# A change to a kernel

A Trainium2 kernel in raw Bass. Each change is traced through the code before it is run; then its result is given, and at the end why.

## The inputs

From the reference program:

~~~python
kernel_name = 'mk_flamingo_gated_d2_seqx_r8_3856e9'
~~~

The reference program's inputs, by name, type and shape:

~~~text
x: float32 [4, 256, 256]
ctx_512: float32 [4, 256, 64]
mask_SxS2_bk1: bool [256, 256]
mask_BxS2_bf0: bool [4, 256]
g_xattn: float32 [2]
g_ffn: float32 [2]
L0_xattn_Wq: float32 [64, 64]
L0_xattn_bq: float32 [64]
L0_xattn_Wk: float32 [64, 64]
L0_xattn_bk: float32 [64]
L0_ffn_router_w: float32 [8, 256]
L0_ffn_shared_gate: float32 [176, 256]
L0_ffn_shared_up: float32 [176, 256]
L0_ffn_shared_down: float32 [256, 176]
L0_ffn_w_gate: float32 [8, 176, 256]
L0_ffn_w_up: float32 [8, 176, 256]
L0_ffn_w_down: float32 [8, 256, 176]
L1_xattn_Wq: float32 [2048, 256]
L1_xattn_w_kc_q: float32 [16, 128, 192]
L1_xattn_w_kc_kv: float32 [16, 128, 64]
L1_xattn_W_qr: float32 [16, 192, 64]
L1_xattn_W_kr: float32 [16, 64, 64]
L1_xattn_Wo: float32 [256, 2048]
L1_ffn_Wr: float32 [256, 8]
L1_ffn_Wg: float32 [8, 256, 256]
L1_ffn_Wu: float32 [8, 256, 256]
L1_ffn_Wd: float32 [8, 256, 256]
~~~

## The kernel

This version passes the check below. Parts that the changes do not touch are left out, as marked.

~~~python
from contextlib import ExitStack
import numpy as np
import concourse.bass as bass
from concourse import mybir
ALU = mybir.AluOpType
ACT = mybir.ActivationFunctionType
F32 = mybir.dt.float32
F32R = mybir.dt.float32r
BF16 = mybir.dt.bfloat16
U8 = mybir.dt.uint8
U32 = mybir.dt.uint32
I32 = mybir.dt.int32
AX = mybir.AxisListType
P = 128
B, S, H = 4, 256, 256
T = S // P
HC = H // P
DC = 64
NE = 8
I0 = 176
J0 = NE * I0 // P
NH = 16
NP = NH // 2
KD, CQ, R = 128, 192, 64
# ... lines 25 to 36 left out
def take(stage, n=1):
    while n != 0:
        if next(stage, "over") == "over":
            assert n is None
            return
        n = n and n - 1
def spread(a, n, b, m):
    for _, s in sorted([((i + 0.5) / n, 0) for i in range(n)] + [((i + 0.5) / m, 1) for i in range(m)]):
# ... lines 45 to 68 stand in the diff
            take(before)
# ... lines 70 to 93 left out
    before, a, heads, w, p, t = a, attn1(B - 1), [ffn1_head(b) for b in range(B)], weights(), plan(), tiles()
# ... lines 95 to 119 left out
    for _ in range(3):
# ... lines 121 to 132 left out
def expert_pieces():
    out = []
    for e in range(NE):
        lo, hi = e * I0, (e + 1) * I0
# ... lines 137 to 140 left out
def flamingo(nc, d, out):
    ctx = ExitStack()
    with ctx:
        def sb(name, shape, dt=F32):
            return ctx.enter_context(nc.sbuf_tensor(name, shape, dt))
        def sem(name):
            return ctx.enter_context(nc.semaphore(name))
        ident = sb("ident", [P, P])
        ident_b = sb("ident_b", [P, P], BF16)
        sel = sb("sel", [P, NH * P], F32R)
# ... lines 151 to 156 left out
        bq0 = sb("bq0", [DC, 1])
        bk0 = sb("bk0", [DC, 1])
        SG = 2 * I0 + NE
        wr1 = sb("wr1", [P, HC, NE])
# ... lines 161 to 167 stand in the diff
        veps = sb("veps", [P, B, T])
# ... lines 169 to 175 stand in the diff
        lgm = sb("lgm", [P, T, NE])
# ... lines 177 to 185 left out
        kv = sb("kv", [P, B * T, DC + 1])
        Kh = sb("Kh", [P, B * S], F32R)
        Kl = sb("Kl", [P, B * S], F32R)
        negm = sb("negm", [P, T, NH])
        negmT = sb("negmT", [P, S], F32R)
        f_d = sb("fold_d", [P, T * H])
# ... lines 192 to 194 left out
        cx = f3A[:, 0:512].rearrange("p (n c) -> p n c", n=B * T)
        cos = f3A[:, 512:640].rearrange("p (t c) -> p t c", t=T)
        sin = f3A[:, 640:768].rearrange("p (t c) -> p t c", t=T)
        accs = f3A[:, 768:1280]
# ... lines 199 to 204 left out
        first = sb("first", [P, 2, NE])
# ... lines 206 to 219 left out
        ranked = sb("ranked", [P, NS * T, 2, NE])
# ... lines 221 to 234 stand in the diff
        NXIN = 4
# ... lines 236 to 238 left out
        def passing(name, shape, dt=F32):
            return layer1.enter_context(nc.sbuf_tensor(name, shape, dt))
# ... lines 241 to 244 left out
        Mq = passing("Mq", [P, 2, HC, NH * DC], F32R)
        w_sgu = passing("w_sgu", [P, HC, SG])
        w_sd = passing("w_sd", [P, 2, H])
        NW, ND = HC * NE * I0, len(PIECES) * H
        late = passing("late", [P, 2 * NW + ND], BF16)
        wg0, wu0 = (late[:, n * NW:(n + 1) * NW].rearrange("p (c n) -> p c n", c=HC) for n in range(2))
        wd0 = late[:, 2 * NW:].rearrange("p (n h) -> p n h", h=H)
        late32 = late[:, :].bitcast(F32)
        mask_add = late32[:, NW:NW + 2048].rearrange("p (n t s) -> p n t s", n=B, t=T)
# ... lines 254 to 263 left out
        cxT = early[0:DC, 0:1024]
        qkT = early[0:DC, 1024:2048].rearrange("p (n a s) -> p n a s", n=2, a=2)
        mask_u8 = early[:, 2048:2048 + 384].bitcast(U8)
        mask_s = mask_u8[:, 0:512].rearrange("p (t s) -> p t s", t=T)
        mask_k = mask_u8[:, 512:1536].rearrange("p (b s) -> p b s", b=B)
# ... lines 269 to 280 stand in the diff
        gv = sb("gv", [P, 2, H])
# ... lines 282 to 296 left out
        bank = [ctx.enter_context(nc.psum_tensor(f"bank{i}", [P, 512], F32)) for i in range(8)]
        def rows(bk):
# ... lines 299 to 306 stand in the diff
        ld_ga = [sem(f"ld_ga_{n}") for n in range(NGA)]
        zeroed = sem("zeroed")
        stored_a = sem("stored_a")
        scattered = sem("scattered")
        y_out = [sem(f"y_out_{n}") for n in range(2)]
        stored = sem("stored")
        S_ = {}
        for n in ("neg_half_set mask_f mask_sum var_eps rstd_ready "
                  "rope_step kT_ready k_hi k_split stats_done fx_ready f0_ready f2_ready f3_ready zero_set perm_set qk_sb qk_ready s0_ready "
# ... lines 316 to 322 stand in the diff
            S_[n] = sem(n)
        cnt = {}
        def done(ins, name, k=1):
            cnt[name] = cnt.get(name, 0) + k
            ins.then_inc(S_[name], k)
        def own(eng, name):
            eng.wait_ge(S_[name], cnt[name])
        def loaded(eng, *names):
            for n in names:
                eng.wait_ge(ld[n], n_ld[n])
        block = ctx.enter_context(nc.Block())
        def load(eng, dst, src, name):
            n_ld[name] += 16
            eng.dma_start(dst, src).then_inc(ld[name], 16)
        FILLS0 = J0 + NE
        def wait_fill0(pe, b, i):
            n = b * FILLS0 + i - 2
            if n >= 0:
                pb, k = divmod(n, FILLS0)
                if k < J0:
                    pe.wait_ge(S_["gu_sb"], pb * J0 + k + 1)
                else:
                    pe.wait_ge(S_["de_sb"], pb * NE + k - J0 + 1)
# ... lines 346 to 377 left out
        def ctx_left(eng, n):
# ... lines 379 to 384 stand in the diff
            return bank[i % 2]
# ... lines 386 to 393 left out
        def w1_free(eng, e):
            if e < 5:
                eng.wait_ge(S_["w_used"], 8 * B)
# ... lines 397 to 407 left out
        def _(sp):
# ... lines 409 to 414 left out
            for b in range(B):
# ... lines 416 to 442 stand in the diff
            load(sp, starts[:], d["starts"], "sort")
            load(sp, first[:], d["first"], "sort")
            sp.wait_ge(S_["zero_set"], 1)
            sp.dma_start(xs.rearrange("(n p) h -> p n h", p=P), zero[:, None, :].to_broadcast([P, SORTED, H])).then_inc(zeroed, 16)
# ... lines 447 to 482 left out
        def _(pool):
# ... lines 484 to 486 left out
            load(pool, mask_k.rearrange("p b k -> p (b k)"), d["mask_k"].to_broadcast([P, B * S]), "mask")
            done(pool.memset(neg_half[:], -0.5), "neg_half_set")
# ... lines 489 to 494 stand in the diff
            done(pool.tensor_scalar(veps[:], mv[:, :, :, 1], EPS, None, ALU.add), "var_eps")
            own(pool, "var_eps")
            done(pool.tensor_tensor(rstd[:].rearrange("p b t -> p (b t)"), veps[:].rearrange("p b t -> p (b t)"),
                                    neg_half[:], ALU.pow), "rstd_ready")
# ... lines 499 to 506 stand in the diff
                own(pool, "rstd_ready")
                done(pool.tensor_scalar(veps[:, b], mv[:, b, :, 1], EPS, None, ALU.add), "var_eps")
# ... lines 509 to 525 left out
            def gather():
                for par in range(2):
                    pool.wait_ge(y_out[par], 16 * ((SORTED + 1 - par) // 2))
# ... lines 529 to 539 left out
            def store(b):
                pool.wait_ge(S_["acc_ready"], 2 * T * (b + 1))
# ... lines 542 to 547 stand in the diff
                cv, rv, kvv = (w.rearrange("p (b t) c -> p b t c", b=B) for w in (cx, rot, kv[:]))
                done(pool.memset(kv[:, :, DC:DC + 1], 1.0), "rope_step")
                done(pool.tensor_tensor(rv[:, :, :, 0:h2], cv[:, :, :, h2:DC], tab(sin, 0, h2), ALU.mult), "rope_step")
                done(pool.tensor_tensor(rv[:, :, :, h2:DC], cv[:, :, :, 0:h2], tab(sin, h2, h2), ALU.mult), "rope_step")
# ... lines 552 to 562 stand in the diff
                if b:
                    own(pool, "cT_lo")
                own(pool, "rstd_ready")
                for n in range(4):
                    pool.wait_ge(S_["q_full"], 4 * b + n + 1)
                    for par in range(2):
# ... lines 569 to 571 left out
                        lo = slice(DC * (1 - par), DC * (1 - par) + DC)
# ... lines 573 to 579 left out
            for n, b in enumerate(LN_ORDER):
                if n in X2 and b:
# ... lines 582 to 595 stand in the diff
                    done(pool.tensor_copy(perm_c[:], xin[:, 0].rearrange("p (a s) -> p a s", a=2)), "perm_set")
# ... lines 597 to 610 left out
                if n == B - 2:
                    pool.wait_ge(S_["s0_masked"], 2 * B)
# ... lines 613 to 615 left out
        def _(act):
            def attn0():
# ... lines 618 to 621 left out
                for b in range(B):
                    act.wait_ge(S_["max0"], b + 1)
# ... lines 624 to 642 stand in the diff
                done(act.activation(flat(fT[:, 0]), bank[0][:], ACT.Copy), "fT0_sb")
# ... lines 644 to 651 left out
                done(act.activation(el[:], lgm[:], ACT.Exp), "router_exp")
                yield
# ... lines 654 to 659 stand in the diff
                if b == 0:
# ... lines 661 to 663 left out
                if b >= 1:
                    act.wait_ge(S_["he_ready"], J0 * b)
                for j in range(J0):
                    act.wait_ge(S_["gu_ready"], b * J0 + j + 1)
# ... lines 668 to 674 left out
                for n in range(8):
                    m = 8 * b + n
                    act.wait_ge(S_["d_ready"], m + 1)
                    if m >= 2:
                        act.wait_ge(S_["cde_ready"], 2 * (m - 1))
# ... lines 680 to 684 left out
            def keys():
                yield
# ... lines 687 to 726 stand in the diff
                act.wait_ge(S_["fT2_ready"], b + 1)
# ... lines 728 to 731 left out
                for n in range(4):
# ... lines 733 to 735 left out
                    for par in range(2):
                        half = slice(DC * par, DC * par + DC)
                        done(act.activation(flat(Qs[half, par, 2 * n:2 * n + 2]), bank1(b, FILL_Q + n)[half, :], ACT.Copy), "q_hi")
                    if b < B - 1:
                        done(act.activation(wait_full(act, b, n), bank1(b, FILL_Q + n)[:], ACT.Copy), "q_full")
# ... lines 741 to 743 left out
                act.wait_ge(S_["mT_ready"], b + 1)
# ... lines 745 to 751 stand in the diff
                        act.wait_ge(S_["sT_ready"], n + 1)
# ... lines 753 to 755 left out
                    if h >= 7 and (h - 7) % 4 == 0:
# ... lines 757 to 761 left out
                        if b < B - 1:
                            done(act.activation(wait_full(act, b, 4 + k), bank_c(b)[:], ACT.Copy), "cT_full")
# ... lines 764 to 767 left out
            def ffn1_head(b):
# ... lines 769 to 772 left out
                else:
                    act.wait_ge(S_["w_used"], 8 * B)
# ... lines 775 to 826 left out
        def _(pe):
            def transpose_f(bk, rows_f, ready):
                for c in range(HC):
                    for t in range(T):
                        ins = pe.transpose(bk[:, c * S + t * P:c * S + (t + 1) * P], rows_f[:, t, c * P:(c + 1) * P], ident[:])
                done(ins, ready)
# ... lines 833 to 842 stand in the diff
                    if b + 1 < B:
                        project(b + 1)
                    pe.wait_ge(S_["qk_sb"], 2 * (b + 1))
# ... lines 846 to 852 stand in the diff
                yield
            def ffn0(b):
                yield
# ... lines 856 to 862 stand in the diff
# ... lines 863 to 865 left out
# ... lines 866 to 872 stand in the diff
# ... lines 873 to 883 left out
                for t in range(T):
                    ins = pe.transpose(bank[0][0:I0 - P, S + t * P:S + (t + 1) * P], hs[:, t, P:I0], ident[:])
                done(ins, "hsT_ready")
# ... lines 887 to 896 stand in the diff
# ... lines 897 to 899 left out
                def weigh(n):
# ... lines 901 to 905 left out
                    pe.wait_ge(S_["cde_ready"], 2 * (m + 1))
# ... lines 907 to 911 left out
                pe.wait_ge(S_["act_const"], 4)
                pe.wait_ge(S_["hsT_sb"], 2 * (b + 1))
                pe.wait_ge(S_["he_ready"], J0 * (b + 1))
                for n in range(8):
                    t, q = n // 4, n % 4
                    bk = wait_fill0(pe, b, J0 + n)
# ... lines 918 to 930 left out
# ... lines 931 to 983 stand in the diff
            def output(b, t, pr):
                if (t, pr) == (0, 0):
                    pe.wait_ge(S_["cT_lo"], 4 * (b + 1))
                    pe.wait_ge(S_["ctx_ready"], NP * (b + 1))
# ... lines 988 to 992 left out
            def attn1(b):
                kb = slice(b * S, (b + 1) * S)
# ... lines 995 to 1003 stand in the diff
                pe.wait_ge(S_["f2_lo"], b + 1)
                for n in range(4):
                    bk = wait_fill1(pe, b, FILL_Q + n)
                    for j in range(2):
                        pr = 2 * n + j
# ... lines 1009 to 1014 left out
                for h in range(NH):
                    par, pr = h % 2, h // 2
                    bk = wait_fill1(pe, b, FILL_S + h)
                    pe.wait_ge(S_["q_split"], 8 * b + 2 * (pr // 2 + 1))
# ... lines 1019 to 1027 left out
                if b:
                    pe.wait_ge(S_["ctx_ready"], NP * b)
# ... lines 1030 to 1033 left out
                def scores_T(h):
                    par, pr = h % 2, h // 2
# ... lines 1036 to 1062 left out
                def turn_ctx(k):
                    pe.wait_ge(S_["ctx_ready"], NP * b + 2 * k + 2)
# ... lines 1065 to 1072 left out
                    for j in range(2):
                        for t in range(T):
                            pr = 2 * k + j
# ... lines 1076 to 1092 left out
            def ffn1_head(b):
# ... lines 1094 to 1101 left out
                else:
                    pe.wait_ge(S_["ctx_ready"], NP * B)
# ... lines 1104 to 1133 left out
            def tiles():
                more = []
                def turn_x(i):
# ... lines 1137 to 1139 left out
                    elif i == 1:
                        pe.wait_ge(S_["de_sb"], NE * B)
# ... lines 1142 to 1146 left out
                def read_table():
                    pe.wait_ge(S_["table_ready"], 1)
                    _, vs = nc.values_load_multi_w_load_instructions(
# ... lines 1150 to 1162 left out
                def gate_up(i):
# ... lines 1164 to 1168 left out
                    if i == 0:
                        pe.wait_ge(S_["de_sb"], NE * B)
                    elif i == 1:
                        pe.wait_ge(S_["y_sum"], B)
# ... lines 1173 to 1215 left out
        def _(dve):
# ... lines 1217 to 1225 left out
            def ln_apply(b, rows_f, sig):
                for t in range(T):
                    done(dve.tensor_scalar(rows_f[:, t], x[:, b, t], mv[:, b, t, 0:1], rstd[:, b, t:t + 1],
                                           ALU.subtract, ALU.mult), sig)
# ... lines 1230 to 1236 left out
            def attn0():
                def qk(b):
# ... lines 1239 to 1260 stand in the diff
                    dve.wait_ge(S_["act_const"], 1)
                    done(dve.reciprocal(small[:, k, 2], small[:, k, 1]), "attn0_step")
# ... lines 1263 to 1348 left out
            def ffn0(b):
# ... lines 1350 to 1355 left out
                if b:
                    dve.wait_ge(S_["gu_ready"], J0 * b)
# ... lines 1358 to 1371 left out
                for j in range(J0):
                    dve.wait_ge(S_["eg_ready"], J0 * b + j + 1)
                    with nc.allow_low_precision(reason="the reference rounds each step of this sigmoid to bfloat16"):
                        done(dve.reciprocal(eg[:, j], eg[:, j]), "e1")
                    if b and j == 0:
                        dve.wait_ge(S_["d_ready"], NE * b)
# ... lines 1378 to 1385 left out
                for n in range(8):
# ... lines 1387 to 1389 left out
                    dve.wait_ge(S_["de_sb"], m + 1)
                    if m >= 2:
                        dve.wait_ge(S_["w_used"], m - 1)
# ... lines 1393 to 1397 left out
                dve.wait_ge(S_["w_used"], 8 * (b + 1))
                done(dve.tensor_tensor(f[:, 0], rows(bank[3]), f[:, 0], ALU.add), "y_sum")
# ... lines 1400 to 1404 left out
            def keys():
                yield
# ... lines 1407 to 1417 stand in the diff
                done(dve.scalar_tensor_tensor(x[:, b], rows(bank[4]), tgate[:, 1:2], x[:, b], ALU.mult, ALU.add), "x3_ready")
                own(dve, "x3_ready")
                later_norm(b)
            def attn1(b):
# ... lines 1422 to 1428 left out
                for n in range(4):
# ... lines 1430 to 1432 left out
                    for par in range(2 if b == B - 1 else 0):
                        hi = slice(DC * par, DC * par + DC)
                        lo = slice(DC * (1 - par), DC * (1 - par) + DC)
# ... lines 1436 to 1454 left out
                for h in range(NH + 4):
                    if h >= 3 and h % 2 and h <= NH + 1:
                        pr = (h - 3) // 2
                        m = NP * b + pr
                        dve.wait_ge(S_["pv_ready"], 2 * (m + 1))
# ... lines 1460 to 1466 stand in the diff
                        done(dve.tensor_tensor(ctxn[:, :, 2 * pr:2 * pr + 2].rearrange("p t a d -> p a t d"), o[:, :, :, 0:DC],
                                               rden[:, m % 2, :, :, None].to_broadcast([P, 2, T, DC]), ALU.mult), "ctx_ready")
# ... lines 1469 to 1535 left out
            def tiles():
# ... lines 1537 to 1541 left out
                def add(n):
# ... lines 1543 to 1599 left out
def down_pieces(w_down):
    rows = w_down.transpose(0, 2, 1).reshape(J0, P, H)
    out = np.zeros((len(PIECES), P, H), w_down.dtype)
    for n, (_, j, lo, hi) in enumerate(PIECES):
        out[n, lo:hi] = rows[j, lo:hi]
    return out
def kernel(**inputs):
# ... lines 1607 to 1610 left out
    arrays = {
# ... lines 1612 to 1616 left out
        "sgT": i["L0_ffn_shared_gate"].T, "suT": i["L0_ffn_shared_up"].T, "rwT": i["L0_ffn_router_w"].T,
# ... lines 1618 to 1629 stand in the diff
        "first": np.broadcast_to(P * np.stack([np.arange(NE, dtype=np.float32), NE - 1 - np.arange(NE, dtype=np.float32)]), (P, 2, NE)),
# ... lines 1631 to 1639 left out
~~~

## The check

Each version is built for the chip and then run in the instruction-level simulator with its race detector on. The run must end, and the outputs must be finite and agree with the reference within bounds. A version can fail by a data race, a semaphore race, a deadlock, NaN or inf, wrong values, a read of memory that it has not written, or a refusal by the build. The simulator fills memory that was never written with NaN and refuses most reads of bytes that still belong to an earlier tile. The race detector takes semaphore waits and drains, with what follows from them, as order. Queue order serves between TensorE's matmuls and transposes, except in the row-tile case below; on another engine it does not order a compute instruction's write after an earlier compute instruction's read, whatever the distance. It also counts as data races, when nothing orders them, two engines on one PSUM bank and 32-partition quadrant, reads included; two matmuls from different row tiles of one tiling mode into one bank and quadrant; and two Pool instructions in which different Q7 cores both read or both write the same 16 partitions, the cores being counted from each operand's start partition. A wait on an engine's compute instruction covers its earlier compute instructions. Most reads of SBUF or PSUM bytes last written under another tensor's name are refused, padding included.

## Change 1, to the kernel above

~~~diff
--- before.py
+++ after.py
@@ -45,24 +45,23 @@
         take((a, b)[s])
 def run_all(attn0, fold, keys, ffn0, attn1, ffn1_head, weights, plan, tiles):
     scores, fo, f, ks, a = attn0(), fold(), ffn0(0), keys(), None
+    take(scores, 2)
+    take(f)
     take(scores)
-    take(fo)
-    take(scores, 2)
+    take(f)
     take(fo)
     take(scores)
     take(f)
-    take(fo)
-    take(ks, 2)
     take(scores)
     take(f)
+    take(fo)
+    take(f)
+    take(fo)
+    spread(f, J0 + 1, fo, 6)
+    take(fo, 2)
     take(ks, None)
-    take(fo)
-    take(f, 3)
-    for n in (3, 3, 2, 2):
-        take(f, n)
-        take(fo)
-    spread(f, J0 + 1 - 10, fo, 4)
-    take(f, NE + 2)
+    spread(f, NE + 2, fo, 4)
+    take(fo, None)
     for b in range(B - 1):
         before, a = a, attn1(b)
         if before:
@@ -161,7 +160,8 @@
         Go = sb("Go", [P, 2, NP, H], F32R)
         probs = sb("probs", [P, 3 * T * S])
         pT = probs[:, :].rearrange("p (n t s) -> p n t s", n=3, t=T)
-        a_kkv = probs[:, 0:NH * DC].rearrange("p (h d) -> p h d", h=NH)
+        ea_s = [probs[:, n * 512:(n + 1) * 512] for n in range(2)]
+        eb_s = [probs[:, 1024 + n * H:1024 + (n + 1) * H] for n in range(2)]
         x = sb("x", [P, B, T, H])
         stats = sb("stats", [P, T, 6])
         mv = sb("mv", [P, B, T, 2])
@@ -169,7 +169,6 @@
         rstd = sb("rstd", [P, B, T])
         f = sb("f", [P, 2, T, H])
         fT = sb("fT", [P, 2, HC, S])
-        sc = fT[:].rearrange("p n c s -> p n (c s)").rearrange("p n (t s) -> p n t s", t=T)
         fTb = sb("fTb", [P, HC, S], BF16)
         small = sb("small", [P, 2, 4, T])
         lg = sb("lg", [P, T, NE])
@@ -221,14 +220,17 @@
         owner = sb("owner", [1, MORE])
         w_at = sb("w_at", [1, 16], I32)
         fold_space = ExitStack()
-        big = fold_space.enter_context(nc.sbuf_tensor("big", [P, 3 * NH * H], F32))
-        a_wq = big[:, 0:4096].rearrange("p (h c) -> p h c", h=NH)
-        a_wo = big[:, 4096:8192].rearrange("p (h c) -> p h c", h=NH)
-        a_kq0 = big[:, 8192:10240].rearrange("p (h k) -> p h k", h=NH)
-        a_kq1 = big[0:R, 10240:12288].rearrange("p (h k) -> p h k", h=NH)
-        mid = fold_space.enter_context(nc.sbuf_tensor("mid", [P, NH // 2 * (CQ + DC)], F32))
-        a_qr = [mid[R * g:R * g + R, 0:NH // 2 * CQ].rearrange("p (h q) -> p h q", h=NH // 2) for g in range(2)]
-        a_kr = [mid[R * g:R * g + R, NH // 2 * CQ:NH // 2 * (CQ + DC)].rearrange("p (h q) -> p h q", h=NH // 2) for g in range(2)]
+        def folding(name, shape):
+            return fold_space.enter_context(nc.sbuf_tensor(name, shape, F32))
+        w_q = folding("w_q", [P, NH, H])
+        w_o = folding("w_o", [P, NH, H])
+        w_kq = folding("w_kq", [P, NH, CQ])
+        w_qra = folding("w_qra", [P, NH, R])
+        w_qrb = folding("w_qrb", [P, NP, R])
+        w_kr = folding("w_kr", [P, NP, DC])
+        w_kv = folding("w_kv", [P, NH, DC])
+        f_s = folding("f_s", [P, 2, H])
+        mt_s = folding("mt_s", [P, 2, H])
         fold_space.close()
         NWIN = 4
         w_in = sb("w_in", [P, NWIN, IC * H])
@@ -269,12 +271,10 @@
         ex = passing("ex", [P, 2, T, S])
         egh = passing("egh", [P, 2 * J0 * S], BF16)
         egh32 = egh[:, :].bitcast(F32)
-        fold_t = accs
-        fold_c0, fold_d = probs[:, 1024:1536], f_d[:, :]
-        fold_c1 = [egh32[0:R, NH * P:NH * P + 512], ex[0:R, 0].rearrange("p t s -> p (t s)")]
         eg, he = (egh[:, n * J0 * S:(n + 1) * J0 * S].rearrange("p (j s) -> p j s", j=J0) for n in range(2))
-        sel32 = egh32[:, 0:NH * P]
         rot = accs.rearrange("p (n c) -> p n c", n=B * T)
+        sc = [accs.rearrange("p (t s) -> p t s", t=T), fT[:, 1].rearrange("p c s -> p (c s)").rearrange("p (t s) -> p t s", t=T)]
+        values0 = [f_d[:, :].rearrange("p (t h) -> p t h", t=T), f[:, 1]]
         layer1.close()
         f3s = sb("f3s", [P, 2, HC * S], F32R)
         gt = sb("gt", [P, 2, H])
@@ -299,8 +299,8 @@
             return bk[:].rearrange("p (t h) -> p t h", t=T)
         def flat(ap):
             return ap.rearrange("p a b -> p (a b)")
-        ld = {n: sem("ld_" + n) for n in ("ident", "sel", "x", "cx", "attn0", "mask", "shared", "wg0", "wu0", "wd0",
-                                          "qr_kr", "kq", "wq", "kkv_wo", "ffn1", "sort")}
+        ld = {n: sem("ld_" + n) for n in ("ident", "x", "cx", "attn0", "mask", "shared", "wg0", "wu0", "wd0",
+                                          "qr_kr", "kq_0", "kq_1", "wq_0", "wq_1", "kkv_wo", "ffn1", "sort")}
         n_ld = {n: 0 for n in ld}
         ld_w1 = [sem(f"ld_w1_{n}") for n in range(NWIN)]
         ld_xin = [sem(f"ld_xin_{n}") for n in range(NXIN)]
@@ -316,7 +316,7 @@
                   "s0_masked max0 exp0 attn0_step x1_ready x2_ready x3_ready half_set w1_hi w1_lo "
                   "fT0_ready fT2_ready fT3_ready fT0_sb f2_hi f2_lo q_full cT_full fT3_sb fTb_ready su_ready gu_ready gu_sb eg_exp eg_ready e1 he_ready "
                   "router_step router_sb router_exp th_ready hs_ready hsT_ready hsT_sb "
-                  "d_ready de_sb cde_ready w_used y_sum c_ready d_fold m_fold g_fold c_sb dfold_sb m_sb g_sb m_lo g_lo act_const "
+                  "d_ready de_sb cde_ready w_used y_sum e_fold ea_sb eb_sb f_fold f_sb mt_fold mt_sb m_fold m_hi m_lo g_fold g_hi g_lo act_const "
                   "q_ready q_hi q_split s_ready m_ready mT_ready mT_sb sT_ready p_ready pv_ready ctx_ready pv_step "
                   "cT_ready cT_hi cT_lo o_ready r1_ready chosen_ready rank_ready plan_step slots_ready table_ready wk_ready "
                   "xT_ready xT_hi xT_lo f3_hi f3_lo comb_ready gu1_ready t1_ready v1_ready h1_ready hT1_ready hT1_hi hT1_lo d1_ready y_sb acc_ready sum_ready").split():
@@ -379,6 +379,16 @@
             eng.wait_ge(S_["cT_full" if n <= 4 * (B - 1) else "cT_lo"], n)
         def bank_v(b, pr):
             return bank[(7, 4)[pr % 2 if b < B - 1 else 0]]
+        def bank_s0(b):
+            return bank[(2, 7)[b % 2]]
+        def bank_ea(s):
+            return bank[(4, 7)[s % 2]]
+        def bank_k(n):
+            return bank[(4, 7)[n]]
+        def fold_out():
+            return bank[6][:, H:2 * H].rearrange("p (c k) -> p c k", c=HC)
+        def m_of(part, pr):
+            return Mq[:, part, :, pr * P:(pr + 1) * P]
         def bank_c(b):
             return bank[0 if b < B - 1 else 4]
         def bank_x(i):
@@ -416,27 +426,27 @@
                 load(sp, x[:, b], xv[:, b], "x")
             load(sp, ident[:], d["ident"], "ident")
             load(sp, ids[:], d["ids"].to_broadcast([P, NE]), "ident")
-            for g in range(2):
-                load(sp, a_qr[g], d["qrT"][8 * g:8 * g + 8].rearrange("h r q -> r h q"), "qr_kr")
-                load(sp, a_kr[g], d["krT"][8 * g:8 * g + 8].rearrange("h r q -> r h q"), "qr_kr")
-            kq = d["kqT"].rearrange("h q k -> q h k")
-            load(sp, a_kq0, kq[0:P], "kq")
-            load(sp, a_kq1, kq[P:CQ], "kq")
-            load(sp, a_wq, d["L1_xattn_Wq"].rearrange("(h k) c -> k h c", k=KD), "wq")
             load(sp, w_sgu[:, :, 0:I0], d["sgT"].rearrange("(c p) n -> p c n", p=P), "shared")
             load(sp, w_sgu[:, :, I0:2 * I0], d["suT"].rearrange("(c p) n -> p c n", p=P), "shared")
             load(sp, w_sgu[:, :, 2 * I0:SG], d["rwT"].rearrange("(c p) n -> p c n", p=P), "shared")
             load(sp, w_sd[:, 0, :], d["sdT"][0:P, :], "shared")
             load(sp, w_sd[0:I0 - P, 1, :], d["sdT"][P:I0, :], "shared")
+            for g in range(2):
+                hs8 = slice(8 * g, 8 * g + 8)
+                load(sp, w_kq[:, hs8], d["kq"][:, hs8], f"kq_{g}")
+                load(sp, w_q[:, hs8], d["wq"][:, hs8], f"wq_{g}")
+                if g == 0:
+                    load(sp, w_qra[:], d["qra"], "qr_kr")
+                    load(sp, w_qrb[:], d["qrb"], "qr_kr")
+                    load(sp, w_kr[:], d["kr"], "qr_kr")
             load(sp, cx, d["ctx_512"].rearrange("b (t p) c -> p (b t) c", p=P), "cx")
             load(sp, cos, d["cos"].rearrange("(t p) c -> p t c", p=P), "cx")
             load(sp, sin, d["sin"].rearrange("(t p) c -> p t c", p=P), "cx")
-            load(sp, sel32, d["sel"], "sel")
-            load(sp, a_kkv, d["L1_xattn_w_kc_kv"].rearrange("h k c -> k h c"), "kkv_wo")
-            load(sp, a_wo, d["woT"].rearrange("(h k) c -> k h c", k=KD), "kkv_wo")
+            load(sp, w_kv[:], d["kkv"], "kkv_wo")
+            load(sp, w_o[:], d["woT"].rearrange("(h k) c -> k h c", k=KD), "kkv_wo")
             load(sp, wr1[:], d["L1_ffn_Wr"].rearrange("(c p) e -> p c e", p=P), "ffn1")
             sp.wait_ge(S_["g_fold"], 4)
-            sp.wait_ge(S_["m_fold"], 4)
+            sp.wait_ge(S_["m_fold"], NP)
             load(sp, xin[:, 0].rearrange("p (a s) -> p a s", a=2), d["perm_c"], "sort")
             load(sp, tri[:], d["tri"], "sort")
             load(sp, steps[:], d["steps"], "sort")
@@ -489,6 +499,8 @@
             loaded(pool, "mask")
             done(pool.tensor_scalar(mask_sf[:], mask_s, MASKED, None, ALU.mult), "mask_f")
             done(pool.tensor_scalar(mask_kf, mask_k, MASKED, None, ALU.mult), "mask_f")
+            load(pool, wg0, d["wg0T"].rearrange("(c p) n -> p c n", p=P), "wg0")
+            load(pool, wu0, d["wu0T"].rearrange("(c p) n -> p c n", p=P), "wu0")
             own(pool, "mask_f")
             own(pool, "neg_half_set")
             pool.wait_ge(S_["stats_done"], 4 * B)
@@ -499,8 +511,6 @@
             for b in range(B):
                 done(pool.tensor_tensor(mask_add[:, b], mask_sf[:],
                                         mask_kf[:, b:b + 1, :].to_broadcast([P, T, S]), ALU.add), "mask_sum")
-            load(pool, wg0, d["wg0T"].rearrange("(c p) n -> p c n", p=P), "wg0")
-            load(pool, wu0, d["wu0T"].rearrange("(c p) n -> p c n", p=P), "wu0")
             def rstd_of(b):
                 n = cnt["rstd_ready"] - 1
                 pool.wait_ge(S_["stats_done"], 4 * B + 4 * (n + 1))
@@ -542,6 +552,7 @@
                 pool.dma_start(out.rearrange("b (t p) h -> p b t h", p=P)[:, b], x[:, b]).then_inc(stored_a, 16)
             def rotate():
                 loaded(pool, "cx")
+                pool.wait_ge(S_["exp0"], 2 * (B - 1))
                 h2 = DC // 2
                 def tab(w, lo, n):
                     return w[:, None, :, lo:lo + n].to_broadcast([P, B, T, n])
@@ -552,11 +563,6 @@
                 done(pool.tensor_tensor(kvv[:, :, :, 0:DC], cv, tab(cos, 0, DC), ALU.mult), "rope_step")
                 own(pool, "rope_step")
                 done(pool.tensor_tensor(kvv[:, :, :, 0:DC], kvv[:, :, :, 0:DC], rv, ALU.add), "rope_step")
-            def m_split(g):
-                for c in range(HC):
-                    pool.wait_ge(S_["m_sb"], 2 * (2 * g + c + 1))
-                    done(pool.tensor_tensor(Mq[:, 1, c, g * 512:(g + 1) * 512], fold_t, Mq[:, 0, c, g * 512:(g + 1) * 512].bitcast(F32),
-                                            ALU.subtract), "m_lo")
             def less(dst, whole, part, sig):
                 done(pool.tensor_tensor(dst, whole, part.bitcast(F32), ALU.subtract), sig)
             def rows_split(b):
@@ -582,14 +588,7 @@
                     ctx_split(b - 1, (0, 1))
                 if n == 1:
                     rotate()
-                    m_split(0)
-                if n == B:
-                    m_split(1)
-                    for k in range(4):
-                        pool.wait_ge(S_["g_sb"], 2 * (k + 1))
-                        done(pool.tensor_tensor(flat(Go[:, 1, 2 * k:2 * k + 2]), fold_t, flat(Go[:, 0, 2 * k:2 * k + 2]).bitcast(F32),
-                                                ALU.subtract), "g_lo")
-                    own(pool, "g_lo")
+                    own(pool, "rope_step")
                     done(pool.memset(zero, 0.0), "zero_set")
                 if n == len(LN_ORDER) - 2:
                     loaded(pool, "sort")
@@ -624,19 +623,17 @@
                     if b >= 2:
                         act.wait_ge(S_["x1_ready"], b - 1)
                     for t in range(T):
-                        done(act.activation(ex[:, b % 2, t], sc[:, b % 2, t], ACT.Exp, bias=small[:, b % 2, 0, t:t + 1],
+                        done(act.activation(ex[:, b % 2, t], sc[b % 2][:, t], ACT.Exp, bias=small[:, b % 2, 0, t:t + 1],
                                             accum_out=small[:, b % 2, 1, t:t + 1]), "exp0")
                     yield
-                loaded(act, "sel")
-                done(act.activation(sel[:], sel32, ACT.Copy), "act_const")
-                done(act.activation(negmT[:], sel32[:, 0:S], ACT.Copy), "act_const")
+                done(act.activation(sel[:].rearrange("p (h k) -> p h k", h=NH), ident[:, 0:NH, None].to_broadcast([P, NH, P]), ACT.Copy),
+                     "act_const")
+                done(act.activation(negmT[:].rearrange("p (h k) -> p h k", h=2), ident[:, 0:2, None].to_broadcast([P, 2, P]), ACT.Copy),
+                     "act_const")
                 yield
             def ffn0(b):
                 yield
                 act.wait_ge(S_["fT0_ready"], b + 1)
-                if b == 0:
-                    act.wait_ge(S_["max0"], B)
-                    own(act, "exp0")
                 if b >= 1:
                     act.wait_ge(S_["su_ready"], 2 * b)
                     act.wait_ge(S_["fTb_ready"], b)
@@ -654,6 +651,8 @@
                 act.wait_ge(S_["hsT_ready"], b + 1)
                 if b >= 1:
                     act.wait_ge(S_["w_used"], 8 * b)
+                else:
+                    act.wait_ge(S_["mask_sum"], B)
                 done(act.activation(hsT[:, 0], bank[0][:, 0:S], ACT.Copy, scale=0.5), "hsT_sb")
                 done(act.activation(hsT[0:I0 - P, 1], bank[0][0:I0 - P, S:2 * S], ACT.Copy, scale=0.5), "hsT_sb")
                 yield
@@ -687,40 +686,33 @@
                 for n in range(2):
                     act.wait_ge(S_["kT_ready"], n + 1)
                     for lo in (0, DC):
-                        done(act.activation(Kh[lo:lo + DC, n * 512:(n + 1) * 512], bank[1 + n][0:DC, :], ACT.Copy), "k_hi")
+                        done(act.activation(Kh[lo:lo + DC, n * 512:(n + 1) * 512], bank_k(n)[0:DC, :], ACT.Copy), "k_hi")
                     yield
             def fold():
-                for g in range(2):
-                    act.wait_ge(S_["c_ready"], g + 1)
-                    if g:
-                        act.wait_ge(S_["x1_ready"], B)
-                    if g:
-                        act.wait_ge(S_["d_fold"], g)
-                    done(act.activation(fold_c0, bank[4][:], ACT.Copy), "c_sb")
-                    done(act.activation(fold_c1[g], bank[5][0:R, :], ACT.Copy), "c_sb")
-                    yield
-                    act.wait_ge(S_["d_fold"], g + 1)
-                    if g:
-                        act.wait_ge(S_["m_fold"], 2 * g)
-                    done(act.activation(fold_d, bank[6][:], ACT.Copy), "dfold_sb")
-                    yield
-                    for c in range(HC):
-                        act.wait_ge(S_["m_fold"], 2 * g + c + 1)
-                        done(act.activation(Mq[:, 0, c, g * 512:(g + 1) * 512], bank[(7, 4)[c]][:], ACT.Copy), "m_sb")
-                        if g + c:
-                            act.wait_ge(S_["m_lo"], 2 * g + c)
-                        else:
-                            act.wait_ge(S_["rope_step"], 5)
-                        done(act.activation(fold_t, bank[(7, 4)[c]][:], ACT.Copy), "m_sb")
-                        yield
+                for s in range(NP + 3):
+                    if s < NP:
+                        act.wait_ge(S_["e_fold"], s + 1)
+                        if s >= 2:
+                            act.wait_ge(S_["f_fold"], s - 1)
+                        done(act.activation(ea_s[s % 2], bank_ea(s)[:], ACT.Copy), "ea_sb")
+                        done(act.activation(eb_s[s % 2], bank[5][:, 0:H], ACT.Copy), "eb_sb")
+                    if 1 <= s < NP + 1:
+                        act.wait_ge(S_["f_fold"], s)
+                        if s >= 3:
+                            act.wait_ge(S_["mt_fold"], s - 2)
+                        done(act.activation(f_s[:, (s - 1) % 2], bank[5][:, H:2 * H], ACT.Copy), "f_sb")
+                    if 2 <= s < NP + 2:
+                        act.wait_ge(S_["mt_fold"], s - 1)
+                        if s >= 4:
+                            act.wait_ge(S_["m_fold"], s - 3)
+                        done(act.activation(mt_s[:, (s - 2) % 2], bank[6][:, 0:H], ACT.Copy), "mt_sb")
+                    if s >= 3:
+                        act.wait_ge(S_["m_fold"], s - 2)
+                        done(act.activation(m_of(0, s - 3), fold_out(), ACT.Copy), "m_hi")
+                    yield
                 for n in range(4):
                     act.wait_ge(S_["g_fold"], n + 1)
-                    done(act.activation(flat(Go[:, 0, 2 * n:2 * n + 2]), bank[5 + n % 3][:], ACT.Copy), "g_sb")
-                    if n:
-                        act.wait_ge(S_["g_lo"], n)
-                    else:
-                        act.wait_ge(S_["m_lo"], 4)
-                    done(act.activation(fold_t, bank[5 + n % 3][:], ACT.Copy), "g_sb")
+                    done(act.activation(flat(Go[:, 0, 2 * n:2 * n + 2]), bank[5 + n % 3][:], ACT.Copy), "g_hi")
                     yield
             def attn1(b):
                 yield
@@ -745,7 +737,7 @@
                 done(act.activation(negmT[0:NH, :], bank[7][0:NH, 0:S], ACT.Copy), "mT_sb")
                 yield
                 if b == 0:
-                    act.wait_ge(S_["g_fold"], 4)
+                    act.wait_ge(S_["f_fold"], NP)
                 for h in range(NH + 4):
                     if h < NH:
                         n = NH * b + h
@@ -833,10 +825,10 @@
             def attn0():
                 loaded(pe, "attn0")
                 def project(b):
-                    if b >= 2:
-                        pe.wait_ge(S_["qk_sb"], 2 * (b - 1))
+                    if b:
+                        pe.wait_ge(S_["qk_sb"], 2 * b)
                     for a, w in enumerate((wq0, wk0)):
-                        ins = pe.matmul(bank[b % 2][0:DC, a * S:(a + 1) * S], w[:], cxT[:, b * S:(b + 1) * S], start=True, stop=True)
+                        ins = pe.matmul(bank[1][0:DC, a * S:(a + 1) * S], w[:], cxT[:, b * S:(b + 1) * S], start=True, stop=True)
                     done(ins, "qk_ready")
                 project(0)
                 for b in range(B):
@@ -846,7 +838,7 @@
                     if b >= 2:
                         pe.wait_ge(S_["s0_masked"], 2 * (b - 2) + 1)
                     for t in range(T):
-                        ins = pe.matmul(bank[2 + b % 2][:, t * S:(t + 1) * S], qkT[:, b % 2, 0, t * P:(t + 1) * P], qkT[:, b % 2, 1],
+                        ins = pe.matmul(bank_s0(b)[:, t * S:(t + 1) * S], qkT[:, b % 2, 0, t * P:(t + 1) * P], qkT[:, b % 2, 1],
                                         start=True, stop=True)
                     done(ins, "s0_ready")
                     yield
@@ -856,7 +848,6 @@
                 pe.wait_ge(S_["f0_ready"], 2 * (b + 1))
                 if b == 0:
                     loaded(pe, "ident")
-                    pe.wait_ge(S_["qk_sb"], 2 * B)
                 else:
                     pe.wait_ge(S_["hsT_sb"], 2 * b)
                     if b >= 2:
@@ -866,7 +857,6 @@
                 pe.wait_ge(S_["fT0_sb"], b + 1)
                 if b == 0:
                     loaded(pe, "shared")
-                    pe.wait_ge(S_["s0_masked"], 2 * B - 1)
                 else:
                     pe.wait_ge(S_["y_sum"], b)
                     if b >= 2:
@@ -887,10 +877,12 @@
                 yield
                 pe.wait_ge(S_["fTb_ready"], b + 1)
                 loaded(pe, "wg0", "wu0")
-                if b == 0:
-                    pe.wait_ge(S_["k_split"], 4)
                 for j in range(J0):
                     bk = wait_fill0(pe, b, j)
+                    if b == 0 and j == 0:
+                        pe.wait_ge(S_["qk_sb"], 2 * B)
+                    if b == 0 and j == 1:
+                        pe.wait_ge(S_["s0_masked"], 2 * (B - 2) + 1)
                     for a, w in enumerate((wg0, wu0)):
                         for c in range(HC):
                             ins = pe.matmul(bk[:, a * S:(a + 1) * S], w[:, c, j * P:(j + 1) * P], fTb[:, c],
@@ -931,53 +923,75 @@
             def keys():
                 yield
                 pe.wait_ge(S_["rope_step"], 5)
+                pe.wait_ge(S_["ea_sb"], NP)
                 for n in range(2):
                     for k in range(4):
-                        ins = pe.transpose(bank[1 + n][0:DC, k * P:(k + 1) * P], kv[:, 4 * n + k, 0:DC], ident[:])
+                        ins = pe.transpose(bank_k(n)[0:DC, k * P:(k + 1) * P], kv[:, 4 * n + k, 0:DC], ident[:])
                     done(ins, "kT_ready")
                     yield
             def fold():
-                for g in range(2):
-                    if g:
-                        pe.wait_ge(S_["m_sb"], 4 * g)
-                        pe.wait_ge(S_["c_sb"], 2 * g)
-                    loaded(pe, "qr_kr")
-                    for k in range(8):
-                        pe.matmul(bank[4][:, k * DC:(k + 1) * DC], a_qr[g][:, k, 0:P], a_kr[g][:, k], start=True, stop=True)
-                        ins = pe.matmul(bank[5][0:R, k * DC:(k + 1) * DC], a_qr[g][:, k, P:CQ], a_kr[g][:, k], start=True, stop=True)
-                    done(ins, "c_ready")
-                    yield
-                    loaded(pe, "kq")
-                    pe.wait_ge(S_["c_sb"], 2 * (g + 1))
-                    if g:
-                        pe.wait_ge(S_["dfold_sb"], g)
-                    for k in range(8):
-                        h = 8 * g + k
-                        o = bank[6][:, k * DC:(k + 1) * DC]
-                        pe.matmul(o, a_kq0[:, h], fold_c0[:, k * DC:(k + 1) * DC], start=True, stop=False)
-                        ins = pe.matmul(o, a_kq1[:, h], fold_c1[g][:, k * DC:(k + 1) * DC], start=False, stop=True)
-                    done(ins, "d_fold")
-                    yield
-                    loaded(pe, "wq")
-                    pe.wait_ge(S_["dfold_sb"], g + 1)
-                    if g:
-                        pe.wait_ge(S_["m_sb"], 4 * g)
+                def both(first):
+                    return ((first + par, slice(DC * par, DC * par + DC)) for par in range(2))
+                def of_q(p):
+                    if p % 4 == 0:
+                        loaded(pe, f"kq_{p // 4}", f"wq_{p // 4}")
+                    if p >= 2:
+                        pe.wait_ge(S_["ea_sb"], p - 1)
+                    elif p == 1:
+                        pe.wait_ge(S_["s0_masked"], 2 * B - 1)
+                    if p:
+                        pe.wait_ge(S_["eb_sb"], p)
+                    for h, half in both(2 * p):
+                        pe.matmul(bank_ea(p)[:, (h % 2) * H:(h % 2 + 1) * H], w_kq[:, h, 0:P], w_q[:, h], start=True, stop=True)
+                    for h, half in both(2 * p):
+                        ins = pe.matmul(bank[5][half, 0:H], w_kq[:, h, P:CQ], w_q[:, h], start=True, stop=True)
+                    done(ins, "e_fold")
+                def of_r(p):
+                    if p == 0:
+                        loaded(pe, "qr_kr")
+                    pe.wait_ge(S_["eb_sb"], p + 1)
+                    if p:
+                        pe.wait_ge(S_["f_sb"], p)
+                    for h, half in both(2 * p):
+                        pe.matmul(bank[5][half, H:2 * H], w_qra[:, h], ea_s[p % 2][:, (h % 2) * H:(h % 2 + 1) * H], start=True, stop=False)
+                        ins = pe.matmul(bank[5][half, H:2 * H], w_qrb[half, p], eb_s[p % 2][half], start=False, stop=True)
+                    done(ins, "f_fold")
+                def of_d(p):
+                    pe.wait_ge(S_["f_sb"], p + 1)
+                    if p:
+                        pe.wait_ge(S_["mt_sb"], p)
+                    for h, half in both(2 * p):
+                        ins = pe.matmul(bank[6][half, 0:H], w_kr[half, p], f_s[half, p % 2], start=True, stop=True)
+                    done(ins, "mt_fold")
+                def turn(p):
+                    pe.wait_ge(S_["mt_sb"], p + 1)
+                    if p:
+                        pe.wait_ge(S_["m_lo"], p)
                     for c in range(HC):
-                        for k in range(8):
-                            ins = pe.matmul(bank[(7, 4)[c]][:, k * DC:(k + 1) * DC], a_wq[:, 8 * g + k, c * P:(c + 1) * P],
-                                            fold_d[:, k * DC:(k + 1) * DC], start=True, stop=True)
-                        done(ins, "m_fold")
-                        yield
+                        ins = pe.transpose(bank[6][:, H + c * P:H + (c + 1) * P], mt_s[:, p % 2, c * P:(c + 1) * P], ident[:])
+                    done(ins, "m_fold")
+                for s in range(NP + 3):
+                    if s < NP:
+                        of_q(s)
+                    if 1 <= s < NP + 1:
+                        of_r(s - 1)
+                    if 2 <= s < NP + 2:
+                        of_d(s - 2)
+                    if s >= 3:
+                        turn(s - 3)
+                    yield
                 loaded(pe, "kkv_wo")
-                pe.wait_ge(S_["m_sb"], 6)
-                pe.wait_ge(S_["dfold_sb"], 2)
                 for n in range(4):
-                    if n == 3:
-                        pe.wait_ge(S_["g_sb"], 2)
+                    if n == 1:
+                        pe.wait_ge(S_["m_lo"], NP)
+                    elif n == 2:
+                        pe.wait_ge(S_["k_split"], 4)
+                    elif n == 3:
+                        pe.wait_ge(S_["g_lo"], 1)
                     for j in range(2):
                         for par in range(2):
                             h = 2 * (2 * n + j) + par
-                            ins = pe.matmul(bank[5 + n % 3][par * DC:(par + 1) * DC, j * H:(j + 1) * H], a_kkv[:, h], a_wo[:, h],
+                            ins = pe.matmul(bank[5 + n % 3][par * DC:(par + 1) * DC, j * H:(j + 1) * H], w_kv[:, h], w_o[:, h],
                                             start=True, stop=True)
                     done(ins, "g_fold")
                     yield
@@ -995,9 +1009,7 @@
                 yield
                 pe.wait_ge(S_["f2_ready"], 2 * (b + 1))
                 if b == 0:
-                    pe.wait_ge(S_["m_sb"], 8)
-                    pe.wait_ge(S_["g_sb"], 8)
-                    pe.wait_ge(S_["m_lo"], 4)
+                    pe.wait_ge(S_["m_lo"], NP)
                     pe.wait_ge(S_["g_lo"], 4)
                 transpose_f(wait_fill1(pe, b, 0), f[:, 1], "fT2_ready")
                 yield
@@ -1239,22 +1251,22 @@
                     dve.wait_ge(S_["qk_ready"], b + 1)
                     if b >= 2:
                         dve.wait_ge(S_["s0_ready"], b - 1)
-                    done(dve.tensor_scalar(qkT[:, b % 2, 0], bank[b % 2][0:DC, 0:S], bq0[:], float(DC) ** -0.5, ALU.add, ALU.mult), "qk_sb")
-                    done(dve.tensor_scalar(qkT[:, b % 2, 1], bank[b % 2][0:DC, S:2 * S], bk0[:], None, ALU.add), "qk_sb")
+                    done(dve.tensor_scalar(qkT[:, b % 2, 0], bank[1][0:DC, 0:S], bq0[:], float(DC) ** -0.5, ALU.add, ALU.mult), "qk_sb")
+                    done(dve.tensor_scalar(qkT[:, b % 2, 1], bank[1][0:DC, S:2 * S], bk0[:], None, ALU.add), "qk_sb")
                 def scores(b):
                     if b >= 2:
                         dve.wait_ge(S_["exp0"], 2 * (b - 1))
                     if b == 0:
                         dve.wait_ge(S_["rstd_ready"], 1)
-                    ln_apply(b, f[:, b % 2], "fx_ready")
+                    ln_apply(b, values0[b % 2], "fx_ready")
                     own(dve, "fx_ready")
                     dve.wait_ge(S_["s0_ready"], b + 1)
-                    done(dve.tensor_tensor(sc[:, b % 2], rows(bank[2 + b % 2]), f[:, b % 2], ALU.mult), "s0_masked")
+                    done(dve.tensor_tensor(sc[b % 2], rows(bank_s0(b)), values0[b % 2], ALU.mult), "s0_masked")
                     own(dve, "s0_masked")
                     dve.wait_ge(S_["mask_sum"], b + 1)
-                    done(dve.tensor_tensor(sc[:, b % 2], sc[:, b % 2], mask_add[:, b], ALU.add), "s0_masked")
+                    done(dve.tensor_tensor(sc[b % 2], sc[b % 2], mask_add[:, b], ALU.add), "s0_masked")
                     own(dve, "s0_masked")
-                    done(dve.tensor_reduce(small[:, b % 2, 0], sc[:, b % 2], AX.X, ALU.max, negate=True), "max0")
+                    done(dve.tensor_reduce(small[:, b % 2, 0], sc[b % 2], AX.X, ALU.max, negate=True), "max0")
                 def add(b):
                     k = b % 2
                     dve.wait_ge(S_["exp0"], 2 * (b + 1))
@@ -1407,11 +1419,19 @@
                 for n in range(2):
                     dve.wait_ge(S_["k_hi"], 2 * n + 2)
                     for lo in (0, DC):
-                        done(dve.tensor_tensor(Kl[lo:lo + DC, n * 512:(n + 1) * 512], bank[1 + n][0:DC, :],
+                        done(dve.tensor_tensor(Kl[lo:lo + DC, n * 512:(n + 1) * 512], bank_k(n)[0:DC, :],
                                                Kh[0:DC, n * 512:(n + 1) * 512].bitcast(F32), ALU.subtract), "k_split")
                     yield
             def fold():
-                for _ in range(12):
+                for s in range(NP + 3):
+                    if s >= 3:
+                        dve.wait_ge(S_["m_hi"], s - 2)
+                        done(dve.tensor_tensor(m_of(1, s - 3), fold_out(), m_of(0, s - 3).bitcast(F32), ALU.subtract), "m_lo")
+                    yield
+                for n in range(4):
+                    dve.wait_ge(S_["g_hi"], n + 1)
+                    done(dve.tensor_tensor(flat(Go[:, 1, 2 * n:2 * n + 2]), bank[5 + n % 3][:], flat(Go[:, 0, 2 * n:2 * n + 2]).bitcast(F32),
+                                           ALU.subtract), "g_lo")
                     yield
             def add_output(b):
                 dve.wait_ge(S_["o_ready"], b + 1)
@@ -1460,7 +1480,7 @@
                         if b and pr == 0:
                             dve.wait_ge(S_["cT_ready"], 4 * b)
                         if b == 0 and pr == 0:
-                            dve.wait_ge(S_["c_ready"], 2)
+                            dve.wait_ge(S_["g_fold"], 4)
                         o = bank_v(b, pr)[:, 0:4 * (DC + 1)].rearrange("p (a t c) -> p a t c", a=2, t=T)
                         done(dve.reciprocal(rden[:, m % 2], o[:, :, :, DC]), "pv_step")
                         own(dve, "pv_step")
@@ -1618,12 +1638,13 @@
         "sdT": i["L0_ffn_shared_down"].T,
         "wg0T": i["L0_ffn_w_gate"].reshape(NE * I0, H).T, "wu0T": i["L0_ffn_w_up"].reshape(NE * I0, H).T,
         "wd0T": down_pieces(i["L0_ffn_w_down"]),
-        "L1_xattn_Wq": i["L1_xattn_Wq"], "kqT": i["L1_xattn_w_kc_q"].transpose(0, 2, 1),
-        "qrT": i["L1_xattn_W_qr"].transpose(0, 2, 1), "krT": i["L1_xattn_W_kr"].transpose(0, 2, 1),
-        "L1_xattn_w_kc_kv": i["L1_xattn_w_kc_kv"], "woT": i["L1_xattn_Wo"].T,
+        "wq": i["L1_xattn_Wq"].reshape(NH, KD, H).transpose(1, 0, 2), "kq": i["L1_xattn_w_kc_q"].transpose(1, 0, 2),
+        "qra": i["L1_xattn_W_qr"][:, 0:P].transpose(1, 0, 2),
+        "qrb": i["L1_xattn_W_qr"][:, P:CQ].reshape(NP, 2, R, R).transpose(1, 2, 0, 3).reshape(P, NP, R),
+        "kr": i["L1_xattn_W_kr"].reshape(NP, 2, DC, R).transpose(1, 3, 0, 2).reshape(P, NP, DC),
+        "kkv": i["L1_xattn_w_kc_kv"].transpose(1, 0, 2), "woT": i["L1_xattn_Wo"].T,
         "L1_ffn_Wr": i["L1_ffn_Wr"], "L1_ffn_Wg": i["L1_ffn_Wg"], "L1_ffn_Wu": i["L1_ffn_Wu"], "L1_ffn_Wd": i["L1_ffn_Wd"],
         "ident": np.eye(P, dtype=np.float32), "ids": np.arange(NE, dtype=np.float32)[None], "cos": cos, "sin": sin,
-        "sel": np.repeat(np.eye(P, NH, dtype=np.float32), P, axis=1),
         "tri": np.broadcast_to(P * np.tril(np.ones((NE, NE), np.float32), -1), (P, NE, NE)),
         "steps": np.broadcast_to(P * np.arange(1, 2 * NS, dtype=np.float32), (P, 2 * NS - 1)),
         "starts": np.broadcast_to(P * np.arange(MORE, dtype=np.float32), (P, MORE)),
~~~

### Trace

1. Hunks in order.
- run_all: new issue order; ffn0(0) is interleaved with attn0, and fold has 11 + 4 steps.
- probs: ea_s[0..1] at 0:1024 and eb_s[0..1] at 1024:1536 replace a_kkv. `sc[0]` leaves fT.
- fold_space: w_q, w_o, w_kq, w_qra, w_qrb, w_kr, w_kv, f_s, mt_s replace big and mid.
- sc = [accs, fT[:,1]]; values0 = [f_d, f[:,1]]; fold_t and sel32 removed.
- Semaphores: kq_0/1, wq_0/1, e_fold, ea_sb, eb_sb, f_fold, f_sb, mt_fold, mt_sb, m_hi, g_hi.
- Bank helpers: bank_s0 is 2 or 7, bank_ea 4 or 7, bank_k 4 or 7, fold_out is bank[6][:, 256:512].
- SP loads relaid; waits m_fold >= 8.
- Pool: wg0/wu0 loads earlier, exp0 wait in rotate, m_split and g_lo removed.
- ACT: sel and negmT built from ident, ffn0 waits changed, keys banks, new fold, f_fold wait.
- PE: project into bank[1], bank_s0, ffn0 waits, keys, fold stages of_q, of_r, of_d, turn.
- DVE: new banks and buffers, m_lo and g_lo, g_fold wait.
- Host: new weight layouts.

2. Space. Old: big 12288 + mid 2048 floats = 57344 bytes per partition. New: 4096+4096+3072+1024+512+512+1024+512+512 = 15360 floats = 61440 bytes. fold_space is closed before later tensors are allocated, and those allocations are partly left out, so no total can be formed.

3. Operands. of_q: w_kq[:, h, 0:P] (K=128, M=128) with w_q[:, h] (N=256) writes half of bank_ea. w_kq[:, h, P:CQ] has M=64 and writes bank[5][half, 0:256], starting at partition 0 or 64. of_d: w_kr[half, p] and f_s[half] start at the partition of the output half, giving tiles (0,0) and (64,64). The DVE m_lo op has one PSUM input, fold_out [P,2,128], matching m_of [P,2,128]. The sel copy reads ident[:, 0:16, None] broadcast to [P,16,128]; sel[p,h,k] = ident[p,h] equals the removed host array, and negmT receives its first 256 columns.

4. attn0 with one projection bank. project(b) waits `qk_sb >= 2*b`, which is both DVE reads of bank[1] for b-1; DVE qk(b) waits `qk_ready >= b+1`. Closed. Scores b=2 reuse bank 2 after `s0_masked >= 1`, b=3 reuses bank 7 after `s0_masked >= 3`, the first DVE op of b=1. Both are the ops that read the bank. sc[0]=accs is rewritten at b=2 after `exp0 >= 2`. rotate writes rot=accs after `exp0 >= 6`, which is the Exp of b=2, last reader of sc[0].

5. ffn0(0) moved forward. It uses bank[0], fT[:,0] and f[:,0]; attn0 now uses banks 1, 2, 7, fT[:,1], f_d and f[:,1], so the removed waits on max0, exp0 and qk_sb guarded overlaps that no longer exist. The fills wait `qk_sb >= 8` at j=0 and `s0_masked >= 5` at j=1, which fit banks 1 and 2; the line choosing the fill bank is left out.

6. Banks 4 and 7 in fold. of_q(0) writes bank 4. of_q(1) writes bank 7 after `s0_masked >= 7`, the read of b=3. of_q(p>=2) waits `ea_sb >= p-1`, the copy of step p-2 from the same bank. keys waits `ea_sb >= 8`. The g_fold step n=2 writes bank 7 after `k_split >= 4`. These close.

7. Bank 5, two column halves. The Trainium skill, "PSUM — Partial Sum Buffer", states that two engines collide on one bank and quadrant even at disjoint columns, so both halves count together. Step s=1: of_q(1) waits `eb_sb >= 1` and writes columns 0:256. of_r(0) waits `eb_sb >= 1` and writes columns 256:512. ACT step 1 runs `act.wait_ge(e_fold, 2)`, copies bank 7, then `activation(eb_s[1], bank[5][:, 0:H])` on all 128 partitions.

8. Question: is that ACT read ordered against of_r(0)'s matmuls into bank[5][half, H:2H]? e_fold reaches 2 at the last matmul of of_q(1). of_r(0) follows on PE and needs eb_sb >= 1, met already by of_q(1). ACT before eb_s[1] has waited only on e_fold 2; `if s >= 2: act.wait_ge(f_fold, s-1)` is skipped at s=1, and `wait_ge(f_fold, s)` stands after the eb copy. PE does not wait for eb_sb >= 2 until of_q(2). The interleaved ffn0 work lies between steps, not inside one, so it adds no edge between these two. PE write and ACT read of bank 5, all four quadrants, have no order.

9. Later trips repeat it. At s=4 ACT waits e_fold 5 and f_fold 3 (of_r(2)), then reads bank 5 while of_r(3) waits only eb_sb 4. At s=7 the pair is eb copy 7 and of_r(6). A second pair: of_q(s+1) waits eb_sb s+1, while the f_s copy from bank 5 comes after that eb copy on ACT; of_q(2) may write columns 0:256 while f_s(0) is read from 256:512, unless interleaved work orders them.

10. Step 0 holds only of_q(0) and its copies, so nothing collides earlier in fold; s=1 is the first fault.

11. Row tiles in of_r. Both matmuls of one half write the same bank and quadrants: w_qra with K=128 and w_qrb[half] with K=64 at row 0 or 64. These are different tiling modes, and the two K=64 matmuls write different halves, so the check's row-tile rule is not met. start=True on one half clears bits of its own quadrants; of_q's groups are complete single matmuls before it, and values survive.

12. Bank 6. At s=3 of_d(1) writes 0:256, then turn(0) waits `mt_sb >= 1` and writes 256:512, while ACT copies mt_s from bank[6][:, 0:H] after mt_fold 2 and before its m_fold wait: the same unordered pair. DVE's m_lo(0) read of fold_out is also unordered with of_d(2), which waits only mt_sb 2, and with ACT's next mt copy.

13. G stage. n=0 writes bank 5; turn(7) waited mt_sb 8, covering all earlier ACT reads. n=1 waits `m_lo >= 8`; n=3 waits `g_lo >= 1`; DVE reads after g_hi. Closed.

14. Counts. m_fold reaches 8, f_fold 8, m_lo 8, g_lo 4, as the new waits require. fold takes in run_all: 1+1+6+2 = 10, then keys, then 4, then the last. of_q(7) lies in the first ten, so ea_sb 8 precedes keys, and k_split precedes n=2. No cycle appears in the printed lines. wg0/wu0 occupy late32 0:2816 floats (NW = 2816), below mask_add at 2816, so the earlier loads do not overlap it.

15. Weighing. The bank 5 conflict of step 8 has no ordering edge on any schedule and arises at fold step 1, ahead of the bank 6 pairs and of any output value. No refusal by the build follows from the printed lines, though the space total is unknown. The forecast is a data race on PSUM bank 5 between of_r(0) and the eb_s[1] copy.

Verdict before the run: it fails with a data race (chance of passing: 4 in 100).

### Result

The version failed with a data race.

~~~text
PsumBankConflict: PSUM bank conflict (core 0): Activation READ(bank5) and the earlier PE WRITE(bank5) both use PSUM bank 5, partitions 0-31, and nothing orders them: the earlier instruction is PE instruction #33 and engine Activation is only synchronized with PE instructions through #32.
Prior Instruction I-1901 :  PE Matmult wait:S[eb_sb]>=1 out=[dt.float32@bank5_set+256:[[512, 64], [1, 256]]] in=[dt.float32@probs_set:[[1536, 128], [1, 256]], dt.float32@w_qra_set:[[1024, 128], [1, 64]]] start_tensor_calc=True stop_tensor_calc=False tile_size=(128, 64) tile_position=(0, 0) 
Current Instruction I-597 : ACT Activation out=[dt.float32@probs_set+1280:[[1536, 128], [1, 256]]] in=[dt.float32@bank5_set:[[512, 128], [1, 256]], 0, 1, 0] func=ActivationFunctionType.Copy  update:S[eb_sb]++1
~~~

## Trying a fix

Steps 7 and 8 found it: I-1901 is of_r(0) writing bank 5 from column 256, and I-597 copies eb_s[1] (probs 1280). ACT needs f_fold before that copy. Steps 9 and 12 name sibling pairs, which need f_sb, m_fold and m_lo waits.

~~~diff
--- before.py
+++ after.py
@@ -693,6 +693,6 @@
                     if s < NP:
                         act.wait_ge(S_["e_fold"], s + 1)
-                        if s >= 2:
-                            act.wait_ge(S_["f_fold"], s - 1)
+                        if s:
+                            act.wait_ge(S_["f_fold"], s)
                         done(act.activation(ea_s[s % 2], bank_ea(s)[:], ACT.Copy), "ea_sb")
                         done(act.activation(eb_s[s % 2], bank[5][:, 0:H], ACT.Copy), "eb_sb")
@@ -704,6 +704,6 @@
                     if 2 <= s < NP + 2:
                         act.wait_ge(S_["mt_fold"], s - 1)
-                        if s >= 4:
-                            act.wait_ge(S_["m_fold"], s - 3)
+                        if s >= 3:
+                            act.wait_ge(S_["m_fold"], s - 2)
                         done(act.activation(mt_s[:, (s - 2) % 2], bank[6][:, 0:H], ACT.Copy), "mt_sb")
                     if s >= 3:
@@ -938,4 +938,5 @@
                     if p >= 2:
                         pe.wait_ge(S_["ea_sb"], p - 1)
+                        pe.wait_ge(S_["f_sb"], p - 1)
                     elif p == 1:
                         pe.wait_ge(S_["s0_masked"], 2 * B - 1)
@@ -961,4 +962,6 @@
                     if p:
                         pe.wait_ge(S_["mt_sb"], p)
+                    if p >= 2:
+                        pe.wait_ge(S_["m_lo"], p - 1)
                     for h, half in both(2 * p):
                         ins = pe.matmul(bank[6][half, 0:H], w_kr[half, p], f_s[half, p % 2], start=True, stop=True)
~~~

ACT now reads banks 5 and 6 only after both PE writes of its step, and PE writes them again only after the ACT and DVE reads of the previous step. Each new wait names an earlier fold step, or PE's part of the same step before ACT's, so no cycle is visible. No space changes. The risk is a second fault in left-out lines, such as an alias or another bank's user. Chance of passing: 77 in 100.

The patched version passed the check.

The pass bears out the bank 5 order and shows that the check finds no further fault once the sibling pairs are ordered too; on a chip the patched version was not run. It cures the fault and keeps both stages in one bank. It gives up overlap: the `ea_s` copy, from bank 4 or 7, also waits for `of_r(s - 1)`, although only the `eb_s` copy needs that. The bank 6 waits and the `f_sb` wait were never tested alone.

## Why change 1 failed

The rule, in the check and in the Trainium skill "PSUM — Partial Sum Buffer": two engines on one bank and quadrant collide even at disjoint columns. Before the change the fold's `c_ready`, `d_fold` and `m_fold` each released the copies only after a stage had finished with its banks, and waits such as `c_sb` and `m_sb` held the next writes. The page reports PSUM_COLLISION, status 1004 and wrong reads, so on a chip the copy can read wrong data when the two overlap.

The trace in hindsight. Steps 7 and 8 decided it. Step 14 miscounts the fold takes before keys: three single `take(fo)`, the spread of 6 and `take(fo, 2)` give 11, not 10, so the spread of 4 covers all four G steps and `take(fo, None)` only ends the generator; `of_q(7)` still precedes keys. Steps 9 and 12 say "only" wrongly: `of_r(3)` and `of_d(2)` each also wait `f_sb >= 3`. That copy comes before the reads in question, so those pairs stay unordered. Step 5 rested on the left-out line that picks the fill bank; step 2 rested partly on left-out allocations and step 14 on left-out waits. The result settles the space doubt: the build accepted the kernel. The further pairs in steps 9 and 12 were not run to a report; the patched version orders them with the `f_fold`, `f_sb`, `m_fold` and `m_lo` waits.

To carry over. When a software-pipelined change places two stages in different column halves of one PSUM bank, check every access to either half by one of TensorE, ScalarE and VectorE against every access to either half by another on the same quadrants, reads against reads included: the waits must order by bank and quadrant, not by columns.
